# A change to a kernel

A Trainium2 kernel in raw Bass. Each change is traced through the code before it is run; then its result is given, and at the end why.

## The inputs

From the reference program:

~~~python
kernel_name = 'mk_decoder_postln_d1_seqx_r8_646e5b'
~~~

The reference program's inputs, by name, type and shape:

~~~text
x: float32 [32, 64, 128]
ctx_1024: float32 [32, 64, 128]
L0_attn_w_qkv: float32 [128, 384]
L0_attn_b_qkv: float32 [384]
L0_attn_w_out: float32 [128, 128]
L0_attn_b_out: float32 [128]
L0_xattn_Wq: float32 [128, 128]
L0_xattn_Wk: float32 [128, 128]
L0_xattn_Wv: float32 [128, 128]
L0_ffn_clip_x: float32 [1]
L0_ffn_clip_down: float32 [1]
L0_ffn_w_gate: float32 [352, 128]
L0_ffn_w_up: float32 [352, 128]
L0_ffn_w_down: float32 [128, 352]
~~~

## The kernel

This version passes the check below. Parts that the changes do not touch are left out, as marked.

~~~python
from contextlib import ExitStack
import concourse.bass as bass
from concourse import mybir
F32 = mybir.dt.float32
BF16 = mybir.dt.bfloat16
ALU = mybir.AluOpType
ACT = mybir.ActivationFunctionType
AX = mybir.AxisListType
P = 128
B, T, C = 32, 64, 128
H, HD = 16, 8
PAIRS = B // 2
GROUPS = 4
GP = PAIRS // GROUPS
GT = 2 * GP * T
STAGES = 2 * GROUPS
TILES = B * T // P
I_FF = 352
CHUNKS = [128, 128, 96]
SCALE = float(HD) ** -0.5
QMAX = 127.0
ROUND = 1.5 * 2.0 ** 23
EPS = 1e-5
TERMS = 6
PIECES = 3
ROWS = TERMS * 2 * HD
MROWS = 2 * PIECES
KW, QW = GT * 2, GT
SMAX = 8
MAX_AFTER = [(0, 1, 2), (3, 4, 5), (6, 7)] + [()] * 5
def is_self(G):
    return G < GROUPS
def side_work(G):
    work = []
    if G >= 2:
        work += [(("x1T" if is_self(G - 2) else "x2T", G - 2), 0)]
    if G >= 2 and G + 2 < STAGES:
        work += [(("q", G + 2), 1)]
    if G + 2 < STAGES:
        work += [(("v", G + 2), 1)]
    if G >= 1 and is_self(G - 1):
        work += [(("attT", G - 1), 2)]
    if G + 1 < STAGES:
        work += [(("max", G + 1), 3)]
    if G >= 1 and is_self(G - 1):
        work += [(("y", G - 1), 4)]
    if G + 3 < STAGES:
        work += [(("k", G + 3), 6)]
    if G == 0:
        work += [(("q", 3), 6)]
    if G == STAGES - 1:
        work += [(("x2T", G - 1), 8)]
    if G == 2:
        work += [(("wguT", 0), 6), (("wdT", 0), 6), (("wds", 0), 6)]
    return sorted(work, key=lambda w: w[1])
NORMS = [4] * (2 * GROUPS - 1) + [2] * 2 + [4] * 4
NORM_X2 = GROUPS
NORM_OUT = 2 * GROUPS + 1
def misc_units():
    order = []
    order.extend([("k", 0), ("q", 0), ("v", 0), ("bias", 0), ("k", 1), ("q", 1), ("max", 0), ("k", 2), ("q", 2), ("v", 1)])
    for G in range(STAGES):
        for i in range(9):
            order.extend(name for name, at in side_work(G) if at == i)
    order.extend([("x2Ta", 0), ("x2Tb", 0), ("xmaxT", 0), ("xmaxB", 0)])
    return {name: n for n, name in enumerate(order)}
def decoder_layer(nc, xT, ctxT, x_lane, w_qkv, b_qk, b_v, w_out, b_out, w_cross, clip_x, clip_down,
                  w_gate, w_up, w_down, ident, causal, ones_rows, out):
    unit = misc_units()
    with ExitStack() as ctx:
        def sb(name, shape, dt=F32):
            return ctx.enter_context(nc.sbuf_tensor(name, shape, dt))
        def ps(name, shape):
            return ctx.enter_context(nc.psum_tensor(name, shape, F32))
        def sem(name):
            return ctx.enter_context(nc.semaphore(name))
        k_dram = nc.dram_tensor("k_pieces", (STAGES, PIECES, 2, P, KW // 2), BF16, kind="Internal").ap()
        q_dram = nc.dram_tensor("q_pieces", (STAGES, PIECES, 2, P, QW // 2), BF16, kind="Internal").ap()
        m_dram = nc.dram_tensor("max_pieces", (STAGES, 2, PIECES, 32, P), BF16, kind="Internal").ap()
        XT = sb("XT", [P, GROUPS, GT])
        CT = sb("CT", [P, GROUPS, GT])
        X1T = sb("X1T", [P, GROUPS, GT])
        X0 = sb("X0", [P, 2, PAIRS // 2, C])
        X1 = sb("X1", [P, 2, PAIRS // 2, C])
        X2 = sb("X2", [P, 2, PAIRS // 2, C])
        X2T = XT[:].rearrange("p g x -> p (g x)")
        kst = [sb(f"k_stack{i}", [P, H * KW // 2], BF16) for i in range(3)]
        qst = [sb(f"q_stack{i}", [P, H * QW // 2], BF16) for i in range(3)]
        vbd = [sb(f"v_blocks{i}", [P, GP, H, 32]) for i in range(3)]
        KP = sb("k_cut", [P, PIECES, KW], BF16)
        QP = sb("q_cut", [P, PIECES, QW], BF16)
        qf, kf = sb("q_full", [P, GT]), sb("k_full", [P, GT])
        mx = sb("neg_max", [P, 64])
        MP = sb("max_split", [64, PIECES, P], BF16)
        m_rest = sb("max_rest", [64, P])
        PT = [sb(f"probs{i}", [P, GT]) for i in range(4)]
        OT = sb("att_lanes", [P, 2, 16, 32])
        rsum = sb("sum_inverse", [P, 2, 16, 2])
        ON = sb("att_norm", [P, 4, C])
        AT = sb("att_T", [P, GT])
        stats, mv = sb("stats", [P, 4, 6]), sb("mean_var", [P, 2, 4, 2])
        rstd, shift, minus_half = sb("rstd", [P, 2, 4]), sb("minus_mean_rstd", [P, 2, 4]), sb("minus_half", [P, 4])
        var_eps, neg_mean = sb("var_eps", [P, 2, 4]), sb("neg_mean", [P, 2, 4])
        Wqkv, Wout, Wx = sb("Wqkv", [P, 3 * C]), sb("Wout", [P, C]), sb("Wx", [P, 3 * C])
        bqk, bv, bo = sb("bqk", [P, 2]), sb("bv", [P, 1]), sb("bo", [P, C])
        bv_cols = sb("bv_cols", [P, P])
        idf, idb = sb("ident_f32", [P, P]), sb("ident_bf16", [P, P], BF16)
        causal_f = sb("causal_f32", [P, 2, T])
        mask_max, mask_exp = sb("mask_max", [P, GT], BF16), sb("mask_exp", [P, GT], BF16)
        clips, sig = sb("clips", [P, 2]), sb("sig", [P, 2])
        WGU, WD = sb("w_gate_up", [P, 6, C]), sb("w_down", [P, I_FF])
        wmax, wscale, winv = sb("w_max", [P, 7]), sb("w_scale", [P, 7]), sb("w_inv", [P, 7])
        WGUq, WDq = sb("w_gate_up_q", [P, 6, C], BF16), sb("w_down_q", [P, I_FF], BF16)
        WguT, WdT = sb("WguT", [P, 2 * I_FF], BF16), sb("WdT", [P, 3, C], BF16)
        diag, wd_row = sb("diag", [P, P]), sb("wd_row", [P, C])
        ones = sb("ones", [P, P])
        xmax, gmax = sb("x_absmax", [P, GROUPS + 1]), sb("abs_max", [P, 4])
        hmax = sb("h_absmax", [P, 12])
        qscale = sb("q_scale", [P, 4])
        gu_scale = sb("gu_scale", [P, 6])
        magic, spare = sb("magic", [P, 1]), sb("spare", [P, 1])
        Xq = sb("Xq", [P, TILES * P], BF16)
        act_silu = PT[0:2]
        h_all = kst[0][:].bitcast(F32).rearrange("p (t x) -> p t x", x=GT)
        h_more = kst[1][:].bitcast(F32).rearrange("p (t x) -> p t x", x=GT)
        hq = kst[2][:].rearrange("p (t x) -> p t x", x=GT)
        h_round = [qst[i][:].bitcast(F32) for i in range(2)]
        def h_of(n):
            return h_all[:, n, :] if n < 8 else h_more[:, n - 8, :]
        SM = [ps(f"scores_max{i}", [P, 512]) for i in range(2)]
        SE = [ps(f"scores_exp{i}", [P, 512]) for i in range(2)]
        OP = [ps(f"att{i}", [P, 512]) for i in range(2)]
        MI = [ps(f"misc{i}", [P, 512]) for i in range(2)]
        xt_in = [sem(f"xt_in{g}") for g in range(GROUPS)]
        ct_in = [sem(f"ct_in{g}") for g in range(GROUPS)]
        w_in, ident_in, x0_in, wx_in, bias_in, ffn_in = (
            sem(n) for n in ("w_in", "ident_in", "x0_in", "wx_in", "bias_in", "ffn_in"))
        ones_in = sem("ones_in")
        consts_set = sem("consts_set")
        masks_set = sem("masks_set")
        rows_clear = sem("rows_clear")
        bias_ready = sem("bias_ready")
        bv_ready = sem("bv_ready")
        bias_added = sem("bias_added")
        misc_ready = sem("misc_ready")
        misc_free = [sem("misc_free0"), sem("misc_free1")]
        smax_ready, smax_free = sem("smax_ready"), sem("smax_free")
        sexp_ready, exp_done, pv_done = sem("sexp_ready"), sem("exp_done"), sem("pv_done")
        att_free = sem("att_free")
        k_split, q_split = sem("k_split"), sem("q_split")
        k_stored, q_stored = sem("k_stored"), sem("q_stored")
        stack_in = [sem(f"stack_in{i}") for i in range(3)]
        mp_ready, mp_stored = sem("mp_ready"), sem("mp_stored")
        max_in = [sem(f"max_in{i}") for i in range(3)]
        on_ready = sem("on_ready")
        var_ready = sem("var_ready")
        rstd_ready = sem("rstd_ready")
        pool_step = sem("pool_step")
        normed = sem("normed")
        y_scaled, out_sum = sem("y_scaled"), sem("out_sum")
        wq_ready = sem("wq_ready")
        sig_exp = sem("sig_exp")
        gmax_ready = sem("gmax_ready")
        qscale_ready = sem("qscale_ready")
        round_done, xq_ready = sem("round_done"), sem("xq_ready")
        gate_ready, silu_done, h_done = sem("gate_ready"), sem("silu_done"), sem("h_done")
        hround_done, hq_ready = sem("hround_done"), sem("hq_ready")
        down_ready = sem("down_ready")
        stored = sem("stored")
        dve_step = sem("dve_step")
        block = ctx.enter_context(nc.Block())
        def group_tiles(x, g, us=(0, 1)):
            return [x[:, b, 2 * g + u, :] for b in range(2) for u in us]
        def norm_tiles(n):
            if n < NORM_X2:
                return group_tiles(X1, n)
            if n < NORM_X2 + GROUPS - 1:
                return group_tiles(X2, n - NORM_X2)
            if n < NORM_OUT:
                return group_tiles(X2, GROUPS - 1, (n - NORM_OUT + 2,))
            flat = X1[:].rearrange("p b u c -> p (b u) c")
            return [flat[:, 4 * (n - NORM_OUT) + i, :] for i in range(4)]
        def wait_read(engine, name):
            engine.wait_ge(misc_free[unit[name] % 2], unit[name] // 2 + 1)
        def pairs(x):
            return x[:].rearrange("p (n b t) -> p n b t", b=2, n=GP)
        def by_half(t):
            return QP[:, t, :].rearrange("p (b n t) -> p n b t", b=2, n=GP)
        def diagonal(t):
            base = KP[:, t, :]
            return bass.AP(base.tensor, base.offset, [list(base.ap[0]), [P, GP], [GP * P + T, 2], [1, T]])
        def copy_x2t(read, name, g, u0, u1):
            m = read(name)
            cols = X2T.rearrange("c (b u x) -> c b u x", b=2, x=P)[:, :, 2 * g + u0:2 * g + u1, :]
            mm = nc.scalar.activation(cols, m[:, 0:2 * P * (u1 - u0)].rearrange("c (b u x) -> c b u x", b=2, x=P), ACT.Copy)
            mm.then_inc(misc_free[unit[name] % 2], 1)
        @block.sync
        def _(sp):
            sp.dma_start(XT[:, 0], xT[:, 0]).then_inc(xt_in[0], 16)
            sp.dma_start(Wqkv[:], w_qkv).then_inc(w_in, 16)
            sp.dma_start(bqk[:], b_qk).then_inc(w_in, 16)
            sp.dma_start(idf[:], ident).then_inc(ident_in, 16)
            sp.dma_start(causal_f[:], causal).then_inc(ident_in, 16)
            def load_ones(i):
                sp.dma_start(kst[i][ROWS:P, :].rearrange("r (n x) -> r n x", x=4 * P),
                             ones_rows.bitcast(BF16).rearrange("r (n x) -> r n x", n=1).to_broadcast((P - ROWS, GP * H // 4, 4 * P))
                             ).then_inc(ones_in, 16)
            load_ones(0)
            sp.dma_start(XT[:, 1], xT[:, 1]).then_inc(xt_in[1], 16)
            def store_k(G):
                sp.wait_ge(k_split, G + 1)
                sp.dma_start(k_dram[G].rearrange("t b p x -> p (t b) x"),
                             KP[:].rearrange("p t (b x) -> p (t b) x", b=2)).then_inc(k_stored, 16)
            def store_q(G):
                sp.wait_ge(q_split, G + 1)
                sp.dma_start(q_dram[G].rearrange("t b p x -> p (t b) x"),
                             QP[:].rearrange("p t (b x) -> p (t b) x", b=2)).then_inc(q_stored, 16)
            def load_k(G):
                sp.wait_ge(k_stored, 16 * (G + 1))
                if G >= 3:
                    sp.wait_ge(sexp_ready, 8 * (G - 2))
                kd = k_dram[G].rearrange("t b (d h) x -> (t b d) (h x)", h=H)
                row = 0
                for pieces in (3, 2, 1):
                    n = pieces * 2 * HD
                    sp.dma_start(kst[G % 3][row:row + n, :], kd[0:n]).then_inc(stack_in[G % 3], 16)
                    row += n
            def load_q(G):
                sp.wait_ge(q_stored, 16 * (G + 1))
                qd = q_dram[G].rearrange("t b (d h) x -> (t b d) (h x)", h=H)
                for r, piece in enumerate((0, 0, 0, 1, 1, 2)):
                    sp.dma_start(qst[G % 3][16 * r:16 * r + 16, :],
                                 qd[16 * piece:16 * piece + 16]).then_inc(stack_in[G % 3], 16)
            def move_max(G):
                sp.wait_ge(mp_ready, G + 1)
                for b in range(2):
                    sp.dma_start(m_dram[G, b].rearrange("t r x -> r t x"),
                                 MP[32 * b:32 * b + 32]).then_inc(mp_stored, 16)
                sp.wait_ge(mp_stored, 32 * (G + 1))
                sp.dma_start(qst[G % 3][ROWS:ROWS + MROWS, :],
                             m_dram[G].rearrange("b t r x -> (b t) (r x)")).then_inc(max_in[G % 3], 16)
# ... lines 242 to 277 left out
        CONSTS = 4 + 3 + 6
# ... lines 279 to 291 left out
            def clear_rows(G):
                if G >= 3:
                    pool.wait_ge(sexp_ready, 8 * (G - 2))
                nc.gpsimd.memset(qst[G % 3][ROWS:P, :].bitcast(F32), 0.0).then_inc(rows_clear, 1)
                pool.wait_ge(rows_clear, G + 1)
# ... lines 297 to 304 left out
            def norm_factors(n):
                k, tiles = n % 2, slice(0, NORMS[n])
                pool.wait_ge(var_ready, n + 1)
                if n >= 2:
                    pool.wait_ge(normed, n - 1)
                nc.gpsimd.tensor_tensor(rstd[:, k, tiles], var_eps[:, k, tiles], minus_half[:, tiles],
                                        ALU.pow).then_inc(pool_step, 1)
                pool.wait_ge(pool_step, n + 1)
                nc.gpsimd.tensor_tensor(shift[:, k, tiles], neg_mean[:, k, tiles], rstd[:, k, tiles],
                                        ALU.mult).then_inc(rstd_ready, 1)
                pool.wait_ge(rstd_ready, n + 1)
            for G in range(STAGES):
                if 3 <= G + 1 < STAGES:
                    clear_rows(G + 1)
                if G >= 1:
                    norm_factors(G - 1)
            norm_factors(STAGES - 1)
            norm_factors(STAGES)
            x1f, x2f = (x[:].rearrange("p b u c -> p (b u) c") for x in (X1, X2))
            for n in range(4):
                pool.wait_ge(y_scaled, n + 1)
                t = x1f[:, 4 * n:4 * n + 4, :]
                nc.gpsimd.tensor_tensor(t, t, x2f[:, 4 * n:4 * n + 4, :], ALU.add).then_inc(out_sum, 1)
                norm_factors(NORM_OUT + n)
        @block.tensor
        def _(pe):
            def claim(name):
                n = unit[name]
                if n >= 2:
                    pe.wait_ge(misc_free[n % 2], n // 2)
                return MI[n % 2]
            def project_k(G):
                if G == 0:
                    pe.wait_ge(w_in, 32)
                if G == GROUPS:
                    pe.wait_ge(wx_in, 32)
                g = G % GROUPS
                w, x = (Wqkv, XT) if is_self(G) else (Wx, CT)
                pe.wait_ge((xt_in if is_self(G) else ct_in)[g], 16)
                m = claim(("k", G))
                nc.tensor.matmul(m[:], w[:, C:2 * C], x[:, g], start=True, stop=True).then_inc(misc_ready, 1)
            def project_q(G):
                g = G % GROUPS
                w, x = (Wqkv, XT) if is_self(G) else (Wx, X1T)
                m = claim(("q", G))
                if not is_self(G):
                    wait_read(pe, ("x1T", g))
                nc.tensor.matmul(m[:], w[:, 0:C], x[:, g], start=True, stop=True).then_inc(misc_ready, 1)
            def project_v(G):
                g = G % GROUPS
                w, x = (Wqkv, XT) if is_self(G) else (Wx, CT)
                m = claim(("v", G))
                for bp in range(GP):
                    mm = nc.tensor.matmul(m[:, bp * C:(bp + 1) * C], x[:, g, bp * P:(bp + 1) * P],
                                          w[:, 2 * C:3 * C], start=True, stop=True)
                mm.then_inc(misc_ready, 1)
            def bias_row():
                m = claim(("bias", 0))
                pe.wait_ge(wx_in, 32)
                pe.wait_ge(bv_ready, 1)
                nc.tensor.matmul(m[:, 0:C], bv_cols[:], Wout[:], start=True, stop=True).then_inc(misc_ready, 1)
            def scores_max(G, i):
                q, k = qst[G % 3], kst[G % 3]
                if i == 0:
                    pe.wait_ge(stack_in[G % 3], 16 * 9 * (G // 3 + 1))
                    pe.wait_ge(rows_clear, G + 1)
                if i == 0 and G < 3:
                    pe.wait_ge(ones_in, 16 * (G + 1))
                if i == 0 and G == 0:
                    pe.wait_ge(masks_set, 3)
                u, h0 = i // 4, 4 * (i % 4)
                n = SMAX * G + i
                s = SM[n % 2]
                if n >= 2:
                    pe.wait_ge(smax_free, n - 1)
                if is_self(G):
                    nc.tensor.matmul(s[:], idb[:], mask_max[:], start=True, stop=False, skip_group_check=True)
                for h in range(h0, h0 + 4):
                    for a in range(2):
                        bp = 2 * u + a
                        mm = nc.tensor.matmul(
                            s[64 * a:64 * a + 64, (h - h0) * P:(h - h0 + 1) * P],
                            q[:, h * 256 + bp * T:h * 256 + bp * T + T],
                            k[:, h * 512 + bp * P:h * 512 + bp * P + P],
                            start=not is_self(G), stop=True, skip_group_check=True)
                mm.then_inc(smax_ready, 1)
            def max_rows(G):
                m = claim(("max", G))
                pe.wait_ge(smax_free, SMAX * (G + 1))
                nc.tensor.transpose(m[0:64, 0:P], mx[:], idf[:]).then_inc(misc_ready, 1)
            def scores_exp(G, i):
                bp, h0 = i // 2, 8 * (i % 2)
                n = 8 * G + i
                s = SE[n % 2]
                q, k = qst[G % 3], kst[G % 3]
                if i == 0:
                    pe.wait_ge(max_in[G % 3], 16 * (G // 3 + 1))
                if n >= 2:
                    pe.wait_ge(exp_done, n - 1)
                if is_self(G):
                    nc.tensor.matmul(s[:], idb[:], mask_exp[:], start=True, stop=False, skip_group_check=True)
                for h in range(h0, h0 + 8):
                    mm = nc.tensor.matmul(s[:, (h - h0) * T:(h - h0 + 1) * T],
                                          k[:, h * 512 + bp * P:h * 512 + bp * P + P],
                                          q[:, h * 256 + bp * T:h * 256 + bp * T + T],
                                          start=not is_self(G), stop=True, skip_group_check=True)
                mm.then_inc(sexp_ready, 1)
            def values(G, i):
                bp, h0 = i // 2, 8 * (i % 2)
                n = 8 * G + i
                if i == 0:
                    wait_read(pe, ("v", G))
                    if G == 0:
                        pe.wait_ge(consts_set, CONSTS)
                if G >= 1:
                    if is_self(G) and i < 2:
                        pe.wait_ge(att_free, 2 * G - 1 + i)
                    if not is_self(G) and i in (0, 4):
                        pe.wait_ge(att_free, 2 * G - 1 + i // 4)
                pe.wait_ge(exp_done, n + 1)
                for h in range(h0, h0 + 8):
                    if is_self(G):
                        strip, bank, col = bp, h // 8, (h % 8) * T
                    else:
                        strip, bank, col = h // 4, bp // 2, (bp % 2) * 256 + (h % 4) * T
                    mm = nc.tensor.matmul(OP[bank][32 * strip:32 * strip + 32, col:col + T], vbd[G % 3][:, bp, h, :],
                                          PT[n % 4][:, (h - h0) * T:(h - h0 + 1) * T], start=True, stop=True,
                                          skip_group_check=True)
                mm.then_inc(pv_done, 1)
            def transposes(name, waits, tiles):
                m = claim(name)
                for s, v in waits:
                    pe.wait_ge(s, v)
                for i, t in enumerate(tiles):
                    mm = nc.tensor.transpose(m[:, i * P:(i + 1) * P], t, idf[:])
                mm.then_inc(misc_ready, 1)
            def out_projection(g):
                m = claim(("y", g))
                wait_read(pe, ("attT", g))
                for t in range(4):
                    mm = nc.tensor.matmul(m[:, t * C:(t + 1) * C],
                                          AT[:, t * P:(t + 1) * P], Wout[:], start=True, stop=True)
                mm.then_inc(misc_ready, 1)
            def ffn_weights():
                m = claim(("wguT", 0))
                pe.wait_ge(wq_ready, 3)
                mb = m[:].bitcast(BF16)
                for i, (slot, rows) in enumerate(((0, P), (1, P), (4, 96), (2, P), (3, P), (5, 96))):
                    col = (i // 3) * I_FF + (i % 3) * P
                    mm = nc.tensor.transpose(mb[:, col:col + rows], WGUq[0:rows, slot, :], idb[0:rows, 0:rows])
                mm.then_inc(misc_ready, 1)
                m = claim(("wdT", 0))
                mb = m[:].bitcast(BF16)
                for i, rows in enumerate(CHUNKS):
                    mm = nc.tensor.transpose(mb[0:rows, i * P:(i + 1) * P], WDq[:, i * P:i * P + rows], idb[:])
                mm.then_inc(misc_ready, 1)
                m = claim(("wds", 0))
                nc.tensor.matmul(m[:, 0:C], ones[:], diag[:], start=True, stop=True).then_inc(misc_ready, 1)
            def side(name, G):
                kind, g = name
                if kind == "k":
                    project_k(g)
                elif kind == "q":
                    project_q(g)
                elif kind == "v":
                    project_v(g)
                elif kind == "max":
                    max_rows(g)
                elif kind == "attT":
                    transposes(name, [(on_ready, g + 1)], [ON[:, t, :] for t in range(4)])
                elif kind == "y":
                    out_projection(g)
                elif kind == "x1T":
                    transposes(name, [(normed, g + 1)], group_tiles(X1, g))
                elif kind == "x2T":
                    transposes(name, [(normed, g + 1)], group_tiles(X2, g - GROUPS))
                elif kind == "wguT":
                    ffn_weights()
            project_k(0)
            project_q(0)
            project_v(0)
            bias_row()
            project_k(1)
            project_q(1)
            for i in range(SMAX):
                scores_max(0, i)
            pe.wait_ge(ident_in, 32)
            max_rows(0)
            project_k(2)
            project_q(2)
            project_v(1)
            for G in range(STAGES):
                for i in range(8):
                    scores_exp(G, i)
                    if i >= 1:
                        values(G, i - 1)
                    if G + 1 < STAGES:
                        for n in MAX_AFTER[i]:
                            scores_max(G + 1, n)
                    for name, at in side_work(G):
                        if at == i:
                            side(name, G)
                values(G, 7)
                for name, at in side_work(G):
                    if at == 8:
                        side(name, G)
            last = GROUPS - 1
            for u, name in enumerate(("x2Ta", "x2Tb")):
                transposes((name, 0), [(normed, STAGES + u)], group_tiles(X2, last, (u,)))
            def spread_max(m_row, m_col, source, step):
                pe.wait_ge(gmax_ready, step)
                nc.tensor.transpose(m_row, source, idf[:]).then_inc(misc_ready, 1)
                pe.wait_ge(gmax_ready, step + 1)
                nc.tensor.matmul(m_col, ones[0:1, :], gmax[0:1, 1:2] if step == 1 else gmax[0:1, 3:4],
                                 start=True, stop=True).then_inc(misc_ready, 1)
            mr, mc = claim(("xmaxT", 0)), MI[unit[("xmaxB", 0)] % 2]
            pe.wait_ge(misc_free[unit[("xmaxB", 0)] % 2], unit[("xmaxB", 0)] // 2)
            spread_max(mr[0:1, 0:P], mc[:, 0:1], gmax[:, 0:1], 1)
            for n in range(12):
                tc, ic = n // 3, n % 3
                rows = CHUNKS[ic]
                if ic == 0:
                    pe.wait_ge(xq_ready, tc + 1)
                if n == 0:
                    wait_read(pe, ("wguT", 0))
                if n >= 2:
                    pe.wait_ge(h_done, n - 1)
                for i, dst in enumerate((SM, SE)):
                    mm = nc.tensor.matmul(dst[n % 2][0:rows, :], WguT[:, i * I_FF + ic * P:i * I_FF + ic * P + rows],
                                          Xq[:, tc * 512:(tc + 1) * 512], start=True, stop=True)
                mm.then_inc(gate_ready, 1)
            spread_max(mr[0:1, P:2 * P], mc[:, 1:2], gmax[:, 2:3], 3)
            down_banks = [OP[0], OP[1], SM[0], SM[1]]
            for n in range(4):
                pe.wait_ge(hq_ready, n + 1)
                if n == 0:
                    wait_read(pe, ("wdT", 0))
                for t in range(4):
                    for ic, rows in enumerate(CHUNKS):
                        mm = nc.tensor.matmul(down_banks[n][:, t * C:(t + 1) * C],
                                              hq[0:rows, 3 * n + ic, t * P:(t + 1) * P], WdT[0:rows, ic, :],
                                              start=(ic == 0), stop=(ic == 2))
                mm.then_inc(down_ready, 1)
        @block.scalar
        def _(act):
            def read(name):
                act.wait_ge(misc_ready, unit[name] + 1)
                return MI[unit[name] % 2]
            def take_k(G):
                if G == 0:
                    act.wait_ge(w_in, 32)
                    act.wait_ge(consts_set, 1)
                if G >= 1:
                    act.wait_ge(k_split, G)
                    act.wait_ge(k_stored, 16 * G)
                bias = bqk[:, 1:2] if is_self(G) else 0.0
                m = read(("k", G))
                nc.scalar.activation(diagonal(0), pairs(m), ACT.Identity, bias=bias)
                nc.scalar.activation(kf[:], m[:], ACT.Identity, bias=bias).then_inc(misc_free[unit[("k", G)] % 2], 1)
            def take_q(G):
                if G >= 1:
                    act.wait_ge(q_split, G)
                    act.wait_ge(q_stored, 16 * G)
                bias = bqk[:, 0:1] if is_self(G) else 0.0
                m = read(("q", G))
                nc.scalar.activation(by_half(0), pairs(m), ACT.Identity, bias=bias)
                nc.scalar.activation(qf[:], m[:], ACT.Identity, bias=bias).then_inc(misc_free[unit[("q", G)] % 2], 1)
            def place_v(G):
                m = read(("v", G))
                if G == 0:
                    act.wait_ge(consts_set, CONSTS)
                if G >= 3:
                    act.wait_ge(pv_done, 8 * (G - 2))
                for b in range(2):
                    half = slice(64 * b, 64 * b + 64)
                    mm = nc.scalar.activation(
                        vbd[G % 3][half].rearrange("p n h x -> p (n h) x")[:, :, 8 * b:8 * b + 8],
                        m[half, :].rearrange("p (n d) -> p n d", d=HD), ACT.Copy)
                mm.then_inc(misc_free[unit[("v", G)] % 2], 1)
            def exps(G, i):
                n = 8 * G + i
                act.wait_ge(sexp_ready, n + 1)
                if n >= 4:
                    act.wait_ge(pv_done, n - 3)
                nc.scalar.activation(PT[n % 4][:], SE[n % 2][:], ACT.Exp, scale=SCALE).then_inc(exp_done, 1)
            def normalise(n):
                act.wait_ge(rstd_ready, n + 1)
                for t, x in enumerate(norm_tiles(n)):
                    mm = nc.scalar.activation(x, x, ACT.Identity, bias=shift[:, n % 2, t:t + 1],
                                              scale=rstd[:, n % 2, t:t + 1])
                mm.then_inc(normed, 1)
            act.dma_start(Wout[:], w_out).then_inc(wx_in, 16)
            act.dma_start(Wx[:], w_cross).then_inc(wx_in, 16)
            act.dma_start(bv[:], b_v).then_inc(bias_in, 16)
            act.dma_start(bo[:], b_out.partition_broadcast(P)).then_inc(bias_in, 16)
            take_k(0)
            take_q(0)
            place_v(0)
            take_k(1)
            take_q(1)
            take_k(2)
            take_q(2)
            place_v(1)
            for G in range(STAGES):
                for i in range(9):
                    if i < 8:
                        exps(G, i)
                    if i == 8 and G >= 1:
                        normalise(G - 1)
                    for (kind, g), at in side_work(G):
                        if at != i:
                            continue
                        if kind == "k":
                            take_k(g)
                        elif kind == "q":
                            take_q(g)
                        elif kind == "v":
                            place_v(g)
                        elif kind == "attT":
                            m = read(("attT", g))
                            for t in range(4):
                                b, u = t // 2, t % 2
                                src = m[:, b * 256:(b + 1) * 256].rearrange("c (h n q) -> c n h q", n=GP, h=2)
                                mm = nc.scalar.activation(
                                    AT[:, t * P:(t + 1) * P].rearrange("c (h q a) -> c a h q", a=2, h=2),
                                    src[:, 2 * u:2 * u + 2], ACT.Copy)
                            mm.then_inc(misc_free[unit[("attT", g)] % 2], 1)
                        elif kind == "x1T":
                            m = read(("x1T", g))
                            for b in range(2):
                                mm = nc.scalar.activation(
                                    X1T[:, g].rearrange("c (u a b t) -> c b u a t", u=2, a=2, b=2)[:, b],
                                    m[:, b * 256:(b + 1) * 256].rearrange("c (u t a) -> c u a t", u=2, a=2), ACT.Copy)
                            mm.then_inc(misc_free[unit[("x1T", g)] % 2], 1)
                        elif kind == "x2T":
                            copy_x2t(read, ("x2T", g), g - GROUPS, 0, 2)
                        elif kind == "wguT":
                            m = read(("wguT", 0))
                            mm = nc.scalar.activation(WguT[:], m[:].bitcast(BF16)[:, 0:2 * I_FF], ACT.Copy)
                            mm.then_inc(misc_free[unit[("wguT", 0)] % 2], 1)
                        elif kind == "wdT":
                            m = read(("wdT", 0))
                            mb = m[:].bitcast(BF16)
                            nc.scalar.activation(WdT[:, 0:2, :], mb[:, 0:2 * P].rearrange("p (n c) -> p n c", n=2), ACT.Copy)
                            mm = nc.scalar.activation(WdT[0:96, 2, :], mb[0:96, 2 * P:3 * P], ACT.Copy)
                            mm.then_inc(misc_free[unit[("wdT", 0)] % 2], 1)
                    if G == 3 and i == 0:
                        act.wait_ge(ffn_in, 16 * 7)
                        nc.scalar.activation(sig[:], clips[:], ACT.Exp, scale=-1.0).then_inc(sig_exp, 1)
            nc.scalar.activation(spare[:], magic[:], ACT.Silu)
            for u, name in enumerate(("x2Ta", "x2Tb")):
                normalise(STAGES - 1 + u)
                copy_x2t(read, (name, 0), GROUPS - 1, u, u + 1)
            act.wait_ge(qscale_ready, 1)
            for n in range(4):
                nc.scalar.activation(h_round[n // 2][:, (n % 2) * 512:(n % 2 + 1) * 512], X2T[:, n * 512:(n + 1) * 512],
                                     ACT.Identity, bias=magic[:], scale=qscale[:, 1:2]).then_inc(round_done, 1)
            for n in range(12):
                rows, ic = CHUNKS[n % 3], n % 3
                slot = (0, 1, 4)[ic]
                act.wait_ge(gate_ready, n + 1)
                if n >= 2:
                    act.wait_ge(h_done, n - 1)
                nc.scalar.activation(act_silu[n % 2][0:rows, :], SM[n % 2][0:rows, :], ACT.Silu,
                                     scale=gu_scale[0:rows, slot:slot + 1]).then_inc(silu_done, 1)
            act.wait_ge(qscale_ready, 2)
            for n in range(4):
                for j in range(3 * n, 3 * n + 3):
                    rows = CHUNKS[j % 3]
                    nc.scalar.activation(h_of(j)[0:rows, :], h_of(j)[0:rows, :], ACT.Identity, bias=magic[0:rows, :],
                                         scale=qscale[0:rows, 3:4]).then_inc(hround_done, 1)
            for n in range(4):
                normalise(NORM_OUT + n)
        @block.vector
        def _(dve):
            steps = [0]
            V = nc.vector
            def chained(ins):
                steps[0] += 1
                ins.then_inc(dve_step, 1)
                dve.wait_ge(dve_step, steps[0])
            def read(name):
                dve.wait_ge(misc_ready, unit[name] + 1)
                return MI[unit[name] % 2]
            def split(G, name):
                wait_read(dve, (name, G))
                full, piece = (qf, by_half) if name == "q" else (kf, diagonal)
                chained(V.tensor_tensor(pairs(full), pairs(full), piece(0), ALU.subtract))
                chained(V.tensor_copy(piece(1), pairs(full)))
                V.tensor_tensor(piece(2), pairs(full), piece(1), ALU.subtract).then_inc(q_split if name == "q" else k_split, 1)
            def reduce_max(G, first, last):
                for i in range(first, last):
                    u, h0 = i // 4, 4 * (i % 4)
                    n = SMAX * G + i
                    dve.wait_ge(smax_ready, n + 1)
                    if i == 0 and G >= 1:
                        dve.wait_ge(misc_ready, unit[("max", G - 1)] + 1)
                    dst = mx[:].rearrange("p (b h u) -> p h b u", h=H, u=2)[:, h0:h0 + 4, :, u]
                    V.tensor_reduce(dst, SM[n % 2][:].rearrange("p (h b k) -> p h b k", h=4, b=2), AX.X, ALU.max,
                                    negate=True).then_inc(smax_free, 1)
            def split_max(G):
                m = read(("max", G))
                if G >= 1:
                    dve.wait_ge(mp_stored, 32 * G)
                chained(V.tensor_copy(MP[:, 0, :], m[0:64, 0:P]))
                mm = V.tensor_tensor(m_rest[:], m[0:64, 0:P], MP[:, 0, :], ALU.subtract)
                mm.then_inc(misc_free[unit[("max", G)] % 2], 1)
                wait_read(dve, ("max", G))
                chained(V.tensor_copy(MP[:, 1, :], m_rest[:]))
                V.tensor_tensor(MP[:, 2, :], m_rest[:], MP[:, 1, :], ALU.subtract).then_inc(mp_ready, 1)
            def take_att(G, bank):
                dve.wait_ge(pv_done, 8 * G + (7 + bank if is_self(G) else 4 * (bank + 1)))
                if is_self(G):
                    src = OP[bank][:].rearrange("p (n q) -> p n q", q=32)
                else:
                    src = OP[bank][:].rearrange("p (a m q) -> p q m a", a=2, m=16)
                V.transpose(OT[:, bank], src).then_inc(att_free, 1)
                dve.wait_ge(att_free, 2 * G + bank + 1)
# ... lines 723 to 735 left out
            def moments(n):
                for t, x in enumerate(norm_tiles(n)):
                    mm = V.bn_stats(stats[:, t, :], x)
                if n >= 2:
                    dve.wait_ge(rstd_ready, n - 1)
                chained(mm)
                k, tiles = n % 2, slice(0, NORMS[n])
                for t in range(NORMS[n]):
                    mm = V.bn_aggr(mv[:, k, t, :], stats[:, t, :])
                chained(mm)
                V.tensor_scalar(neg_mean[:, k, tiles], mv[:, k, tiles, 0], -1.0, None, ALU.mult)
                V.tensor_scalar(var_eps[:, k, tiles], mv[:, k, tiles, 1], EPS, None, ALU.add).then_inc(var_ready, 1)
            def group(x, g):
                return x[:, :, 2 * g:2 * g + 2, :].rearrange("p b u c -> p b (u c)")
            def finish_self(g):
                m = read(("y", g))
                if g == 0:
                    dve.wait_ge(bias_added, 4)
                mm = V.tensor_tensor(group(X1, g), m[:].rearrange("p (b x) -> p b x", b=2), group(X0, g), ALU.add)
                mm.then_inc(misc_free[unit[("y", g)] % 2], 1)
                wait_read(dve, ("y", g))
                moments(g)
            def finish_cross(g, n, us=(0, 1)):
# ... lines 759 to 762 left out
                for b in range(2):
                    mm = V.tensor_tensor(X2[:, b, 2 * g + u0:2 * g + u1, :].rearrange("p u (q d) -> p (u q) d", d=HD),
                                         t[:, :, 8 * b:8 * b + 8],
                                         r[:, :, b:b + 1].to_broadcast((P, 16 * len(us), HD)), ALU.mult)
                chained(mm)
                x1, x2 = (x[:, :, 2 * g + u0:2 * g + u1, :].rearrange("p b u c -> p b (u c)") for x in (X1, X2))
                chained(V.tensor_tensor(x2, x2, x1, ALU.add))
                moments(n)
            def abs_max(g, n, us=(0, 1)):
                dve.wait_ge(normed, n + 1)
                x = X2[:, :, 2 * g + us[0]:2 * g + us[-1] + 1, :].rearrange("p b u c -> p b (u c)")
                return V.tensor_reduce(xmax[:, n - NORM_X2:n - NORM_X2 + 1], x, AX.XY, ALU.max, apply_absolute_value=True)
            def quantise_weights():
                dve.wait_ge(ffn_in, 16 * 7)
                parts = [(slice(0, P), slice(0, 4)), (slice(0, 96), slice(4, 6))]
                for r, s in parts:
                    V.tensor_reduce(wmax[r, s], WGU[r, s, :], AX.X, ALU.max, apply_absolute_value=True)
                chained(V.tensor_reduce(wmax[:, 6:7], WD[:], AX.X, ALU.max, apply_absolute_value=True))
                for r, s in parts + [(slice(0, P), slice(6, 7))]:
                    mm = V.tensor_scalar(wscale[r, s], wmax[r, s], 1.0 / QMAX, None, ALU.mult)
# ... lines 783 to 786 left out
                for slot in range(6):
                    r = slice(0, P) if slot < 4 else slice(0, 96)
                    mm = V.tensor_scalar(WGU[r, slot, :], WGU[r, slot, :], winv[r, slot:slot + 1], ROUND, ALU.mult, ALU.add)
                mm = V.tensor_scalar(WD[:], WD[:], winv[:, 6:7], ROUND, ALU.mult, ALU.add)
                chained(mm)
                for w in [WGU[r, s, :] for r, s in parts] + [WD[:]]:
                    mm = V.tensor_scalar(w, w, ROUND + QMAX, ROUND - QMAX - 1, ALU.min, ALU.max)
                chained(mm)
                for q, w in [(WGUq[r, s, :], WGU[r, s, :]) for r, s in parts]:
# ... lines 796 to 798 left out
            def clamp(dst, src, src_ready, first, done, every):
                for n in range(len(dst) + 1):
                    if n < len(dst):
                        dve.wait_ge(src_ready, first + n + 1)
                        steps[0] += 1
                        V.tensor_scalar(dst[n], src[n], ROUND + QMAX, ROUND, ALU.min, ALU.subtract).then_inc(dve_step, 1)
                    if n >= 1:
                        dve.wait_ge(dve_step, steps[0] - (n < len(dst)))
                        mm = V.tensor_scalar(dst[n - 1], dst[n - 1], -QMAX - 1, None, ALU.max)
                        if n % every == 0:
                            mm.then_inc(done, 1)
# ... lines 810 to 827 left out
            for G in range(STAGES):
# ... lines 829 to 845 left out
                if G >= 1:
                    if is_self(G - 1):
                        finish_self(G - 1)
                    else:
                        finish_cross(G - 1 - GROUPS, G - 1)
                if G + 3 < STAGES:
# ... lines 852 to 870 left out
            chained(abs_max(GROUPS - 1, STAGES, (1,)))
            V.tensor_reduce(gmax[:, 0:1], xmax[:], AX.X, ALU.max).then_inc(gmax_ready, 1)
            m_row = read(("xmaxT", 0))
            V.tensor_reduce(gmax[0:1, 1:2], m_row[0:1, 0:P], AX.X, ALU.max).then_inc(gmax_ready, 1)
            m_col = read(("xmaxB", 0))
            chained(V.tensor_scalar(qscale[:, 0:1], m_col[:, 0:1], sig[:, 0:1], 1.0 / QMAX, ALU.mult, ALU.mult))
# ... lines 877 to 883 left out
            for n in range(13):
# ... lines 885 to 889 left out
                if n >= 1:
                    rows = CHUNKS[(n - 1) % 3]
                    dve.wait_ge(h_done, n)
                    mm = V.tensor_reduce(hmax[0:rows, n - 1:n], h_of(n - 1)[0:rows, :], AX.X, ALU.max,
                                         apply_absolute_value=True)
            chained(mm)
            V.tensor_reduce(gmax[:, 2:3], hmax[:], AX.X, ALU.max).then_inc(gmax_ready, 1)
            dve.wait_ge(misc_ready, len(unit) + 1)
            V.tensor_reduce(gmax[0:1, 3:4], m_row[0:1, P:2 * P], AX.X, ALU.max).then_inc(gmax_ready, 1)
            dve.wait_ge(misc_ready, len(unit) + 2)
            chained(V.tensor_scalar(qscale[:, 2:3], m_col[:, 1:2], sig[:, 1:2], 1.0 / QMAX, ALU.mult, ALU.mult))
            V.reciprocal(qscale[:, 3:4], qscale[:, 2:3]).then_inc(qscale_ready, 1)
# ... lines 902 to 904 left out
            def quantise_h(n):
                units = range(3 * n, 3 * n + 3)
                clamp([hq[0:CHUNKS[j % 3], j, :] for j in units], [h_of(j)[0:CHUNKS[j % 3], :] for j in units],
                      hround_done, 3 * n, hq_ready, 3)
            def scale_y(n):
                dve.wait_ge(down_ready, n + 1)
                V.tensor_tensor(x1f[:, 4 * n:4 * n + 4, :], down_banks[n][:].rearrange("p (n c) -> p n c", c=C),
                                wd_row[:].rearrange("p (n c) -> p n c", n=1).to_broadcast((P, 4, C)),
                                ALU.mult).then_inc(y_scaled, 1)
            def out_moments(n):
                dve.wait_ge(out_sum, n + 1)
                moments(NORM_OUT + n)
# ... lines 917 to 928 left out
def kernel(x, ctx_1024, L0_attn_w_qkv, L0_attn_b_qkv, L0_attn_w_out, L0_attn_b_out, L0_xattn_Wq, L0_xattn_Wk,
# ... lines 930 to 933 left out
    def by_group(a):
        a = np.asarray(a).reshape(2, GROUPS, GP, T, C)
        return a.transpose(4, 1, 2, 0, 3).reshape(C, GROUPS, GT)
    def by_channel(w):
        return np.asarray(w).reshape(C, H, HD).transpose(0, 2, 1).reshape(C, C)
    x_lane = np.asarray(x).reshape(TILES, 2, T, C).transpose(2, 1, 0, 3).reshape(P, TILES, C)
    wqkv = [np.asarray(L0_attn_w_qkv)[:, i * C:(i + 1) * C] for i in range(3)]
# ... lines 941 to 959 left out
    args = [nc.dram_tensor(n, a.shape, mybir.dt.from_np(a.dtype), kind="ExternalInput").ap() for n, a in arrays.items()]
    args.append(nc.dram_tensor("out_lane", (P, TILES, C), F32, kind="ExternalOutput").ap())
    decoder_layer(nc, *args)
    got = np.asarray(run(nc, [arrays], core_ids=[0]).results[0]["out_lane"])
    return got.reshape(T, 2, TILES, C).transpose(2, 1, 0, 3).reshape(B, T, C)
~~~

## The check

Each version is built for the chip and then run in the instruction-level simulator with its race detector on. The run must end, and the outputs must be finite and agree with the reference within bounds. A version can fail by a data race, a semaphore race, a deadlock, NaN or inf, wrong values, a read of memory that it has not written, or a refusal by the build. The simulator fills memory that was never written with NaN and refuses most reads of bytes that still belong to an earlier tile. The race detector takes semaphore waits and drains, with what follows from them, as order. Queue order serves between TensorE's matmuls and transposes, except in the row-tile case below; on another engine it does not order a compute instruction's write after an earlier compute instruction's read, whatever the distance. It also counts as data races, when nothing orders them, two engines on one PSUM bank and 32-partition quadrant, reads included; two matmuls from different row tiles of one tiling mode into one bank and quadrant; and two Pool instructions in which different Q7 cores both read or both write the same 16 partitions, the cores being counted from each operand's start partition. A wait on an engine's compute instruction covers its earlier compute instructions. Most reads of SBUF or PSUM bytes last written under another tensor's name are refused, padding included.

## Change 1, to the kernel above

~~~diff
--- before.py
+++ after.py
@@ -27,7 +27,11 @@
 MROWS = 2 * PIECES
 KW, QW = GT * 2, GT
 SMAX = 8
-MAX_AFTER = [(0, 1, 2), (3, 4, 5), (6, 7)] + [()] * 5
+def max_units(G, i):
+    if G + 1 == STAGES:
+        return ()
+    table = [(0, 1, 2, 3), (4, 5), (6, 7)] if G == 0 else [(), (0, 1), (2, 3), (4, 5), (6, 7)]
+    return table[i] if i < len(table) else ()
 def is_self(G):
     return G < GROUPS
 def side_work(G):
@@ -41,7 +45,7 @@
     if G >= 1 and is_self(G - 1):
         work += [(("attT", G - 1), 2)]
     if G + 1 < STAGES:
-        work += [(("max", G + 1), 3)]
+        work += [(("max", G + 1), 2 if G == 0 else 4)]
     if G >= 1 and is_self(G - 1):
         work += [(("y", G - 1), 4)]
     if G + 3 < STAGES:
@@ -495,12 +499,11 @@
             project_v(1)
             for G in range(STAGES):
                 for i in range(8):
+                    for n in max_units(G, i):
+                        scores_max(G + 1, n)
                     scores_exp(G, i)
                     if i >= 1:
                         values(G, i - 1)
-                    if G + 1 < STAGES:
-                        for n in MAX_AFTER[i]:
-                            scores_max(G + 1, n)
                     for name, at in side_work(G):
                         if at == i:
                             side(name, G)
~~~

### Trace

1. Hunks in order.
 - Hunk 1 replaces the constant `MAX_AFTER` by `max_units(G, i)`. Stage 0 gives units 0-3, 4-5, 6-7 at i = 0, 1, 2. Stages 1 to 6 give 0-1, 2-3, 4-5, 6-7 at i = 1, 2, 3, 4. Stage 7 gives none. It touches the order of writes to `SM[0]`, `SM[1]` and the `smax_ready`/`smax_free` pair.
 - Hunk 2 moves `("max", G + 1)` in `side_work` from 3 to 2 (G = 0) or 4. It touches `misc_units`, the `MI` banks and `misc_ready`/`misc_free`.
 - Hunk 3 puts the `scores_max` calls in front of `scores_exp(G, i)` instead of behind `values(G, i - 1)`.

2. Do the tables issue every unit once, in order? Stage 0: 0..7 over three trips. Stages 1 to 6: trip 0 is empty, then pairs to trip 4. `table[i] if i < len(table) else ()` covers the remaining trips. `scores_max` uses `n = SMAX * G + i`, so n runs 8..15 in stage 0, 16..23 in stage 1, up to 56..63 in stage 6. The `smax_ready` count still equals n + 1 after unit n. The bank `SM[n % 2]` still alternates, with `pe.wait_ge(smax_free, n - 1)` meaning that unit n - 2 has been reduced.

3. Does moving `max` renumber the misc units? `sorted(work, key=lambda w: w[1])` is stable. For G = 2 the old order was x1T 0, q 1, v 1, attT 2, max 3, y 4, k 6, then the weight units at 6. The new positions have max 4 and y 4; max is appended before y, so it stays first. For G = 0 the order is v 1, max 2, k 6, q 6, as before. In stages 5 and 6 there is neither attT nor y, and x2T, q, v come before max and k after it. `misc_units` therefore returns the same numbers.

4. The PE issues sides with `if at == i` over the same list, so misc issue order equals unit order. `claim` waits `misc_free[n % 2] >= n // 2` and keeps its meaning. ACT also walks `side_work`, but it has no branch for `max` or `y`, so its sequence of exps and takes is unchanged.

5. Does `max_rows` come after its units? For G = 0, trip 2 issues units 6 and 7 at its head and `side` runs `max_rows(1)` at its tail. For G = 1, trip 4 does the same for `max_rows(2)`. It waits `smax_free >= SMAX * (G + 1)`, which is 16 and 24, reachable because all units are already issued. The next stage overwrites `mx` only after `dve.wait_ge(misc_ready, unit[("max", G - 1)] + 1)`. That read and overwrite stay ordered.

6. Could stage 0 hang by putting four units before `scores_exp(0, 0)`? Unit n = 8 needs `stack_in[1] >= 144`, `rows_clear >= 2` and `ones_in >= 32`. `load_k(1)` and `load_q(1)` wait for `k_stored` and `q_stored`; k1 and q1 are projected before the loop, and the `sexp_ready` wait in `load_k` starts at G = 3. `clear_rows(1)` has no such wait either. Unit 11 needs `smax_free >= 10`, that is, reductions of units 8 and 9. `reduce_max(1, ...)` waits on `smax_ready` and on `max` 0, which is issued before the loop. None of these printed waits needs an exp of stage 0.

7. A later stage: `scores_max(4, 0)` at G = 3, i = 1 needs the stack of slot 1. `load_k(4)` waits `sexp_ready >= 16`, the exps of stages 0 and 1; `clear_rows(4)` waits the same value. The PE has passed 24 by then. k4 was projected at stage 1 trip 6 and q4 at stage 2 trip 1, after x1T 0. The new position is later than the old one, so this gains slack.

8. Are the stack rewrites still ordered behind the moved reads? Slot G % 3 is rewritten behind `sexp_ready >= 8 * (G - 2)`, which is the last exp unit of stage G - 3. All `scores_max(G - 3)` matmuls are issued in stage G - 4 (for G = 3, before the loop), ahead of that unit on the same queue; the Trainium skill states that matmuls complete in program order. The max rows are written by `move_max(G)` only after `mp_ready`, which follows the reduction of all eight units. Those bytes cannot change under a `scores_max` read.

9. PSUM: do moved matmuls meet another engine in one bank? `SM` is read by the DVE alone and rewritten behind `smax_free`. `SE` keeps `exp_done >= n - 1`, `OP` keeps `att_free`, and `MI` keeps `claim`. The Trainium skill makes same-bank access in one quadrant by two engines an error, reads included; each of these handshakes excludes it. No new row tile appears, since the moved matmuls contract over all 128 partitions and their outputs are at 0 and 64.

10. New PE waits now stand between max units. In stage 1, units 16 and 17 go before `values(1, 0)`, which waits `att_free >= 1`. Units 18 and 19 follow, then `values(1, 1)` with `att_free >= 2`, then attT 0 with `on_ready >= 1`; units 20 to 23 come after attT. Could the DVE sit in `reduce_max(2, ...)` on unit 18 or 20 while the PE waits for `take_att` or `on_ready`? That needs the DVE to place those reductions before `take_att(0, bank)` or `normalise_self(0)`. The stage body of the DVE loop is left out, so the order is not decided by printed lines.

11. What the printed lines do bound: `take_att(0, 0)` and `take_att(0, 1)` need `pv_done` 7 and 8, both issued at the end of stage 0, before any stage 1 unit. A DVE that takes attention first needs nothing from the moved units and closes the cycle. The old PE order already required `take_att(0, 0)` before reduction of unit 3 of the eight. It did not force `on_ready` before units 4 to 7, so a residual hang risk remains.

12. Cross stages: `values(4, 0)` waits `att_free >= 7` after units 0 and 1, and `values(4, 4)`, in trip 5, waits 8 after all units. At stage 7 no max unit is issued. x1T at trip 0 now precedes unit 0; its `normed >= G - 1` comes from `normalise(G - 2)`, which ACT issues in trip 8 of stage G - 1. That work belongs to the preceding stage on ACT, and `moments(G - 2)` to the preceding DVE trip.

13. Does the later max hold up the stage end? `split_max(2)` starts after trip 4; `scores_exp(2, 0)` waits `max_in[2] >= 16`. The PE still runs trips 5 to 7 without needing it except for `claim` of k, which waits for the max unit's `misc_free`, released by `split_max` after its two reads. That depends only on `max_rows` and on `mp_stored` of the previous stage.

14. Weighing: numbering, banks, stack reuse and counts close. No race, unwritten read or changed value follows from reordering independent PE work. The riskiest new access is the write of units 2 to 7 behind `values` and attT; the line `pe.wait_ge(smax_free, n - 1)` orders its bank, while its liveness rests on the DVE serving attention first, consistent with printed `take_att` waits. The forecast is a pass, with a deadlock as the main alternative.

Verdict before the run: it passes the check (chance of passing: 68 in 100).

### Result

The version passed the check.

## Why change 1 passed

A near version deadlocked:

~~~text
DeadlockException: Deadlock detected!
simulate(): machine quiescent with 44 timeline(s) still parked — deadlock:
  core 0 I-145: parked on SemWait { wait: SyncWait { sync_type: semaphore, id: 137, ant_name: Some("mp_ready"), wait_mode: sem_ge_imm, wait_value: Some(3), wait_reg: None }, receive_overhead_ns: 0 }
  core 0 I-2646: parked on SemWait { wait: SyncWait { sync_type: semaphore, id: 126, ant_name: Some("sexp_ready"), wait_mode: sem_ge_imm, wait_value: Some(13), wait_reg: None }, receive_overhead_ns: 4 }
[cut]
~~~

From that version to this one:

~~~diff
--- before.py
+++ after.py
@@ -46,5 +46,5 @@
         work += [(("attT", G - 1), 2)]
     if G + 1 < STAGES:
-        work += [(("max", G + 1), 2 if G == 0 else 3)]
+        work += [(("max", G + 1), 2 if G == 0 else 4)]
     if G >= 1 and is_self(G - 1):
         work += [(("y", G - 1), 4)]
~~~

The likeliest break was `max_rows` placed ahead of units it waits for. The rule comes from the code: the PE runs its instruction stream in program order, and `max_rows(G)` holds it at `pe.wait_ge(smax_free, SMAX * (G + 1))`, so all eight `scores_max(G, ...)` units must be issued earlier.

For stages 1 to 6 `max_units` puts units 6 and 7 at the head of trip 4. `2 if G == 0 else 4` puts the transpose at the tail of trip 4, behind them. Stage 0 has both at trip 2.

The near version had `2 if G == 0 else 3`. In stage 1, `max_rows(2)` at the tail of trip 3 waits for `smax_free` 24, while only units 16 to 21 are issued; 22 and 23 sit behind that wait. By then `scores_exp(1, 3)` has brought `sexp_ready` to 12, so ACT's `exps(1, 4)` parks on 13. `split_max(2)` cannot run, so `move_max(2)` parks on `mp_ready` 3. Both values are in the message; the printed part does not show the PE's own wait, but the counts fit this cycle.

On a chip. No chip run of this version is shown, and a pass in the simulator leaves that open.

The trace in hindsight. The pass was forecast for a sound reason: step 5 set units 6 and 7 against the transpose, trip 2 in stage 0 and trip 4 in stage 1. Step 14 instead names as riskiest the writes behind `values`, closed by `pe.wait_ge(smax_free, n - 1)`; the near run shows the transpose's trip was the tight place.

Step 3 is false in "x2T, q, v come before max and k after it": stage 5 has x1T, q, v, max; stage 6 has x2T, max; neither has k. The unit numbers still stand.

Step 9 is too wide in "`SM` is read by the DVE alone": the feed-forward part writes its gate products to `SM`, and ACT reads them with `ACT.Silu`. That happens after the stage loop, so the step's conclusion on the moved units stands.

Steps 10, 11 and 13 rest partly on the left-out DVE loop. The pass settles their hang doubt for the simulated program only.

To carry over. When units on an in-order queue are moved to later trips, check that the instruction waiting for the count of all of them on that same queue still comes after the last one, in every stage's table.
